# A change to a kernel

A Trainium2 kernel in raw Bass. Each change is traced through the code before it is run; then its result is given, and at the end why.

## The inputs

From the reference program:

~~~python
kernel_name = 'mk_prb_d1_jaxref_r4_92fa31'
~~~

The reference program's inputs, by name, type and shape:

~~~text
L0_attn_x: float32 [2, 1024, 512]
L0_attn_Wq: float32 [512, 512]
L0_attn_Wk: float32 [512, 512]
L0_attn_Wv: float32 [512, 512]
L0_attn_Wo: float32 [512, 512]
L0_ffn_router_weight: float32 [8, 512]
L0_ffn_e_score_correction_bias: float32 [8]
L0_ffn_gate_w: float32 [8, 352, 512]
L0_ffn_up_w: float32 [8, 352, 512]
L0_ffn_down_w: float32 [8, 512, 352]
L0_ffn_shared_gate_w: float32 [704, 512]
L0_ffn_shared_up_w: float32 [704, 512]
L0_ffn_shared_down_w: float32 [512, 704]
~~~

## The kernel

This version passes the check below. Parts that the changes do not touch are left out, as marked.

~~~python
# ... lines 1 to 5 stand in the diff
BF16 = mybir.dt.bfloat16
I32 = mybir.dt.int32
ALU = mybir.AluOpType
ACT = mybir.ActivationFunctionType
AX = mybir.AxisListType
B, S, D = 2, 1024, 512
T = B * S
H, DK = 16, 32
P = 128
NT = T // P
KC = D // P
TBW = 512
NTB = T // TBW
E, F = 8, 352
NSH = 2
NST = (2 * T + E * (P - 1)) // P
NSLOT = NST * P
FCH = [(0, 128), (128, 128), (256, 96)]
NORM_SLOTS, YS = 4, 4
FIRST_AT = [1, 8]
ROW_SLOTS, GS = 8, 4
EPS = 1e-5
ORDER = [half * (D // P) + n for n in range(D // P) for half in range(2)]
# ... lines 29 to 34 stand in the diff
MASKED = -1e30
def wait(eng, sem, value):
    if not (isinstance(value, int) and value <= 0):
        eng.wait_ge(sem, value)
def pipeline(eng, count, unroll, stages, back=0):
    deepest = max(lag for lag, _ in stages)
    first = max(1, -(-(deepest + back) // unroll))
    last = count // unroll
    def step(i, c):
        for lag, stage in stages:
            turn, at = divmod(c - lag, unroll)
            if isinstance(i, int):
                if 0 <= unroll * (i + turn) + at < count:
                    stage(i + turn, at)
            else:
                stage(i + turn, at)
    for i in range(min(first, last)):
        for c in range(unroll):
            step(i, c)
    if last > first:
        with eng.Fori(first, last) as i:
            for c in range(unroll):
                step(i, c)
    for c in range(count - unroll * last + deepest):
        step(last + c // unroll, c % unroll)
def moe_attention_kernel(nc, x, wqk, wv, wo, router, bias, gate, up, down, sgate, sup, sdown, out):
    qk_hi = nc.dram_tensor("qk_hi", [2 * D, T], F32, kind="Internal").ap()
    qk_lo = nc.dram_tensor("qk_lo", [2 * D, T], F32, kind="Internal").ap()
    v_dram = nc.dram_tensor("v_rows", [P, NT, H, 2 * DK], F32, kind="Internal").ap()
# ... lines 64 to 70 stand in the diff
        slot_of = ctx.enter_context(nc.sbuf_tensor("slot_of", [P, NT, 2], I32))
        entry = ctx.enter_context(nc.sbuf_tensor("entry", [P, NT, 2, 2], F32))
        slot_table = ctx.enter_context(nc.sbuf_tensor("slot_table", [P, NST, 2], F32))
        expert_of = ctx.enter_context(nc.sbuf_tensor("expert_of", [P, NST], I32))
        work = ctx.enter_context(nc.sbuf_tensor("work", [P, NT, D], F32))
        r_hi = ctx.enter_context(nc.sbuf_tensor("r_hi", [P, KC, E], F32R))
        r_lo = ctx.enter_context(nc.sbuf_tensor("r_lo", [P, KC, E], F32R))
        def counters(name, n):
            return [ctx.enter_context(nc.semaphore(f"{name}{k}")) for k in range(n)]
        w_loaded = counters("w_loaded", W_SLOTS)
        head_loaded = counters("head_loaded", HEAD_SLOTS)
# ... lines 82 to 84 left out
        qk_stored = counters("qk_stored", 2)
        (xt_stored,) = counters("xt_stored", 1)
        y_stored = counters("y_stored", YS)
        (experts_ready,) = counters("experts_ready", 1)
# ... lines 89 to 103 stand in the diff
                    blocks_ctx.enter_context(nc.sbuf_tensor(f"xt{n}", [P, 2, KC, TBW], F32R))
# ... lines 105 to 110 stand in the diff
                project_phase(nc, wqk, r_hi, r_lo, bias, xt, w_raw, w_loaded, ident, chosen, weight,
# ... lines 112 to 127 stand in the diff
    def sbuf(name, shape, dt=F32):
        return ctx.enter_context(nc.sbuf_tensor(name, shape, dt))
    def psum(name, shape):
        return ctx.enter_context(nc.psum_tensor(name, shape, F32))
# ... lines 132 to 137 stand in the diff
    c, (h, b) = g % HEAD_SLOTS, head_of(g)
    cols = slice(b * S, (b + 1) * S)
    for n, (q_src, k_src) in enumerate(((qk_hi, qk_hi), (qk_hi, qk_lo), (qk_lo, qk_hi))):
        at = slice(n * DK, (n + 1) * DK)
        eng.dma_start(qs[at, c, :].bitcast(F32), q_src[h * DK:(h + 1) * DK, cols]
                      ).then_inc(head_loaded[c], 16)
        eng.dma_start(ks[at, c, :].bitcast(F32), k_src[D + h * DK:D + (h + 1) * DK, cols]
                      ).then_inc(head_loaded[c], 16)
def wait_head_stored(eng, g, qk_stored):
    h, n = head_of(g)[0], len(qk_stored)
    for chunk in (h * DK // P, (D + h * DK) // P):
        at = ORDER.index(chunk)
        eng.wait_ge(qk_stored[at % n], 32 * (at // n + 1))
def row_numbers(slot_table, j):
    return bass.IndirectOffsetOnAxis(slot_table[:, j, 0:1].bitcast(I32), 0)
def load_expert(eng, e, gate, up, down, gu_sb, d_sb, expert_loaded):
# ... lines 154 to 157 left out
    at = len(FCH) * e
    eng.dma_start(d_sb[:, at:at + 2, :], down[e, 0:2 * P, :].rearrange("(k p) d -> p k d", p=P)
                  ).then_inc(loaded, 16)
    eng.dma_start(d_sb[0:FCH[-1][1], at + 2, :], down[e, 2 * P:F, :]).then_inc(loaded, 16)
def norm_phase(nc, x, wv, wqk, xt, w_raw, w_loaded, ident, v_dram, xn_dram, out, work, v_stored,
               xn_stored, zeros_stored, router, r_hi, r_lo, passed):
    with ExitStack() as ctx:
        sbuf, psum, sem = allocator(nc, ctx)
        U = NORM_SLOTS
# ... lines 167 to 205 left out
        with nc.Block() as block:
            @block.sync
            def _(sp):
                def load(i, c):
# ... lines 210 to 245 left out
            def _(dve):
# ... lines 247 to 259 left out
                def invert(i, c):
                    t = U * i + c
                    wait(dve, std_ready, t + 1)
                    nc.vector.reciprocal(rstd[:, c:c + 1], std[:, c:c + 1]).then_inc(rstd_ready, 1)
# ... lines 264 to 271 left out
                def lo(i, c):
# ... lines 273 to 299 left out
            def _(act):
# ... lines 301 to 311 left out
                def hi(i, c):
# ... lines 313 to 351 left out
def project_phase(nc, wqk, r_hi, r_lo, bias, xt, w_raw, w_loaded, ident, chosen, weight, earlier_of,
                  count_of, shared_w, sgate, sup, sdown, qk_hi, qk_lo, qs, ks, head_loaded, work,
                  norm_stored, zeros_stored, qk_stored, xt_dram, xt_stored, slot_table, slots_dram):
    with ExitStack() as ctx:
        sbuf, psum, sem = allocator(nc, ctx)
        U = 2
        CH = 2 * D // P
        w_hi = sbuf("w_hi", [P, U, KC, P], F32R)
        w_lo = sbuf("w_lo", [P, U, KC, P], F32R)
# ... lines 361 to 406 left out
        with nc.Block() as block:
# ... lines 408 to 481 left out
            def _(pe):
# ... lines 483 to 497 left out
                def multiply(i, c):
# ... lines 499 to 532 left out
            def _(pool):
# ... lines 534 to 585 left out
                hi, lo = shared_w[2]
                for n, part in ((2, (slice(0, P), slice(0, 2))), (3, (slice(0, w), slice(2, 3)))):
                    at = (*part, slice(0, D))
# ... lines 589 to 593 left out
            def _(dve):
# ... lines 595 to 599 left out
                def evacuate(i, c):
# ... lines 601 to 603 left out
                    for n in range(NTB):
                        cols = slice(n * TBW, (n + 1) * TBW)
                        wait(dve, q_hi_ready, NTB * t + n + 1)
                        nc.vector.tensor_tensor(stage_lo[:, c, cols], ps_q[n][:, :],
                                                stage_hi[:, c, cols].bitcast(F32),
                                                ALU.subtract).then_inc(q_lo_ready, 1)
# ... lines 610 to 631 left out
                pipeline(dve, CH, U, [(0, split), (1, evacuate), (0, weigh), (0, take_ranks)],
                         back=CH)
def fill_counts(cost, total, first, last, each):
    low, high = 0.0, 10000.0
    for _ in range(60):
        mid = (low + high) / 2
        if sum(max(0.0, mid - cost[c]) / each for c in range(first, last)) < total:
            low = mid
# ... lines 640 to 642 left out
    for c in range(first, last):
        want += max(0.0, high - cost[c]) / each
        counts[c] = min(total, round(want)) - done
# ... lines 646 to 659 stand in the diff
              (1, 0), (1, 6), (1, 1), (1, 5), (1, 2), (1, 7), (1, 3), (1, 4)]
    PIECES = [(t, k0, min(TBW, P * (t + 1) - k0)) for t, k0 in (
        (6, 0), (5, 0), (6, TBW), (7, 0), (7, TBW), (2, 0), (4, 0), (3, 0), (1, 0), (0, 0),
        (4, TBW), (5, TBW))]
    AHEAD = 2 * NB
# ... lines 665 to 674 stand in the diff
    DIAGONAL = [n for n, (qb, kt) in enumerate(BLOCKS) if kt >= 4 * qb]
    def span(n):
        qb, kt = BLOCKS[n]
# ... lines 678 to 681 left out
    NF = len(FCH)
    UNITS = NSH * NTB
    GROUP = 3 * KC
    UP_END = [2 * GROUP * (k + 1) for k in range(NF)]
# ... lines 686 to 700 left out
    def step_of(unit, m):
        return next(s for s in range(ALL) if FILLED[s + 1] > PER_UNIT * unit + m)
# ... lines 703 to 708 left out
    HIDDEN_AT, HIDDEN_HI_AT, HIDDEN_LO_AT = [chunks_at(2 * GROUP, lag) for lag in (1, 2, 3)]
    ADD_AT = {}
    for n in range(4 * UNITS):
# ... lines 712 to 717 stand in the diff
    BASE_AT = {0: 0, **{s + 4: unit + 1 for s, unit in STORE_AT.items() if unit + 1 < UNITS}}
    RAW_AT = {NB: 0, **{s + 2: ks[0] + 1 for s, ks in SPLIT_AT.items() if ks[0] + 1 < NF}}
    DOWN_RAW_AT = {2 * NB + 4 * k: k for k in range(NF)}
    TABLE_AT = STEPS // 2
    with ExitStack() as ctx:
        sbuf, psum, sem = allocator(nc, ctx)
# ... lines 724 to 728 left out
        row_stage = sbuf("row_stage", [QT, HS, P], F32R)
        NP, NPH, NPL = 4, 6, 5
        NM = 2
        prob = sbuf("prob", [P, NP, TBW])
# ... lines 733 to 740 stand in the diff
        d_raw = sbuf("d_raw", [P, NF, D])
        tanh = sbuf("tanh", [P, TBW])
        gated = sbuf("gated", [P, TBW])
        hid = sbuf("hid", [P, TBW])
# ... lines 745 to 755 left out
        before = sbuf("before", [P, NT, E])
# ... lines 757 to 776 left out
        lo_dve = sem("lo_dve")
# ... lines 778 to 788 stand in the diff
        gated_ready = sem("gated_ready")
# ... lines 790 to 801 left out
        d_lo_ready = sem("d_lo_ready")
# ... lines 803 to 808 stand in the diff
                    if 0 <= s - lag < STEPS:
                        stage(s - lag)
        with nc.Block() as block:
            @block.sync
            def _(sp):
# ... lines 814 to 818 left out
                def load_values(g):
                    c, (h, b) = g % V_SLOTS, head_of(g)
                    wait(sp, pv_done, NB * (g - V_SLOTS + 1))
                    sp.dma_start(vs[:, c, :, 0:2 * DK].bitcast(F32),
                                 v_dram[:, b * QT:(b + 1) * QT, h, :]).then_inc(values_loaded[c], 16)
                def place_output(s):
                    if s % NB not in ENDS:
                        return
                    g, half = s // NB, BLOCKS[s % NB][0]
                    (h, b), n = head_of(g), g % QUAD
                    at = slice(n * DK, (n + 1) * DK)
                    if g == 0 and half == 0:
                        for stored in qk_stored:
# ... lines 832 to 855 stand in the diff
                                 ).then_inc(xt_loaded, 16)
# ... lines 857 to 870 left out
                def load_gate_up(k):
                    f0, w = FCH[k]
                    wait(sp, gu_lo_ready, 2 * k)
                    for n, src in enumerate((sgate, sup)):
                        sp.dma_start(gu_raw[:, n, :, 0:w], src[1, :, :, f0:f0 + w]
                                     ).then_inc(gu_raw_loaded, 16)
# ... lines 877 to 882 stand in the diff
                    if s < V_SLOTS:
                        load_values(s)
                    if s % NB == NB // 2 and V_SLOTS <= s // NB - 1 < HEADS:
# ... lines 886 to 893 stand in the diff
                        store_acc(STORE_AT[s])
# ... lines 895 to 905 left out
                sp.wait_ge(acc_stored, 64 * UNITS)
                sp.wait_ge(table_loaded, 16)
            @block.gpsimd
            def _(pool):
# ... lines 910 to 1034 left out
                def lo(s):
# ... lines 1036 to 1050 left out
            def _(act):
# ... lines 1052 to 1076 left out
                def hi(s):
# ... lines 1078 to 1080 left out
                    nc.scalar.activation(prob_hi[:, s % NPH, 0:w], prob[:, s % NP, 0:w],
                                         ACT.Copy).then_inc(hi_ready, 1)
                def copy_o(s):
                    if s % NB not in ENDS:
# ... lines 1085 to 1091 stand in the diff
                    for n in TANH_AT.get(s, ()):
                        w = FCH[n % NF][1]
# ... lines 1094 to 1097 left out
                def hidden_hi(s):
                    for n in HIDDEN_HI_AT.get(s, ()):
                        w = FCH[n % NF][1]
                        act.wait_ge(hid_ready, n + 1)
# ... lines 1102 to 1107 stand in the diff
                        act.wait_ge(up_done, NF * LAST + k + 1)
                        act.wait_ge(gu_raw_loaded, 32 * (k + 1))
                        for n, w_hi in enumerate((sg_hi, su_hi)):
                            nc.scalar.activation(w_hi[:, :, f0:f0 + w], gu_raw[:, n, :, 0:w],
                                                 ACT.Copy).then_inc(gu_hi_ready, 1)
                    for k in DOWN_SPLIT_AT.get(s, ()):
                        f0, w = FCH[k]
                        act.wait_ge(y_done, 4 * (LAST + 1))
                        act.wait_ge(d_raw_loaded, 16 * (k + 1))
                        nc.scalar.activation(sd_hi[0:w, k, :], d_raw[0:w, k, :],
                                             ACT.Copy).then_inc(d_hi_ready, 1)
                for s in range(ALL):
                    for lag, stage in ((COPY, copy_o), (EXP, exp), (ROW + 1, row), (HI, hi),
                                       (ROW + 6, load_row)):
                        if 0 <= s - lag < STEPS:
                            stage(s - lag)
# ... lines 1124 to 1129 stand in the diff
                    g, c = s // NB, s // NB % HS
                    t, k0, w = PIECES[s % NB]
# ... lines 1132 to 1136 left out
                    if k0 + w == P * (t + 1):
                        nc.vector.tensor_tensor_reduce(
                            ps_m[s % NM][:, 0:w], ps_m[s % NM][:, 0:w], causal[:, TBW - w:], 1.0, MASKED,
                            ALU.add, ALU.max, maxima[:, c, t:t + 1]).then_inc(m_read, 1)
# ... lines 1141 to 1148 left out
                def lo(s):
# ... lines 1150 to 1153 left out
                    dve.wait_ge(hi_ready, s + 1)
                    wait(dve, pv_done, s - NPL + 1)
# ... lines 1156 to 1180 stand in the diff
                        dve.wait_ge(tanh_ready, n + 1)
                        wait(dve, hid_ready, n)
                        nc.vector.scalar_tensor_tensor(gated[0:w, :], tanh[0:w, :], 1.0,
                                                       ps_f[0][0:w, :], ALU.add,
                                                       ALU.mult).then_inc(gated_ready, 1)
                def hidden(s):
                    for n in HIDDEN_AT.get(s, ()):
                        w = FCH[n % NF][1]
                        dve.wait_ge(up_done, n + 1)
                        dve.wait_ge(gated_ready, n + 1)
                        wait(dve, hid_lo_ready, n)
                        nc.vector.scalar_tensor_tensor(hid[0:w, :], gated[0:w, :], 0.5,
                                                       ps_f[1][0:w, :], ALU.mult,
                                                       ALU.mult).then_inc(hid_ready, 1)
                def hidden_lo(s):
                    for n in HIDDEN_LO_AT.get(s, ()):
                        w = FCH[n % NF][1]
                        dve.wait_ge(hid_hi_ready, n + 1)
                        nc.vector.tensor_tensor(hid_lo[0:w, n % NF, :], hid[0:w, :],
                                                hid_hi[0:w, n % NF, :].bitcast(F32),
                                                ALU.subtract).then_inc(hid_lo_ready, 1)
                def add(s):
                    for n in ADD_AT.get(s, ()):
                        unit, q = divmod(n, 4)
                        dve.wait_ge(y_done, n + 1)
# ... lines 1206 to 1211 stand in the diff
                        for n, (w_hi, w_lo) in enumerate(((sg_hi, sg_lo), (su_hi, su_lo))):
                            dve.wait_ge(gu_hi_ready, 2 * k + n + 1)
                            nc.vector.tensor_tensor(w_lo[:, :, f0:f0 + w], gu_raw[:, n, :, 0:w],
                                                    w_hi[:, :, f0:f0 + w].bitcast(F32),
                                                    ALU.subtract).then_inc(gu_lo_ready, 1)
                    for k in DOWN_SPLIT_AT.get(s - 1, ()):
                        f0, w = FCH[k]
                        dve.wait_ge(d_hi_ready, k + 1)
                        nc.vector.tensor_tensor(sd_lo[0:w, k, :], d_raw[0:w, k, :],
                                                sd_hi[0:w, k, :].bitcast(F32),
                                                ALU.subtract).then_inc(d_lo_ready, 1)
                for s in range(ALL):
                    gate(s)
# ... lines 1225 to 1235 stand in the diff
                    g, c = s // NB, s // NB % HS
                    t, k0, w = PIECES[s % NB]
                    if s % NB == 0:
                        pe.wait_ge(head_loaded[c], 96 * (g // HS + 1))
# ... lines 1240 to 1243 left out
                def turn_row(s):
# ... lines 1245 to 1249 left out
                    nc.tensor.transpose(ps_row[0:QT, :], maxima[:, c, 0:QT],
                                        ident[:, :]).then_inc(row_turned, 1)
# ... lines 1252 to 1288 left out
                def gate_or_up(unit, m):
                    k, r = divmod(m, 2 * GROUP)
                    part, j = divmod(r, GROUP)
# ... lines 1292 to 1302 left out
                    w_hi, w_lo = ((sg_hi, sg_lo), (su_hi, su_lo))[part]
# ... lines 1304 to 1309 left out
                def down(unit, m):
# ... lines 1311 to 1318 left out
                    if term == 0 and k == 0:
                        if unit == LAST + 1 and q == 0:
                            pe.wait_ge(d_lo_ready, NF)
                        if q < 2:
                            pe.wait_ge((gated_ready, hid_ready)[q], NF * (unit + 1))
                        else:
                            pe.wait_ge(y_added, 4 * unit + q - 1)
                    if term == 0 and q == 0:
                        pe.wait_ge(hid_lo_ready, NF * unit + k + 1)
# ... lines 1328 to 1341 left out
                for s in range(ALL):
# ... lines 1343 to 1347 left out
                    if 0 <= s - VALUE < STEPS:
                        value(s - VALUE)
                    if not starts:
                        shared(s)
# ... lines 1352 to 1388 stand in the diff
                    sp.dma_start(out[bass.ds(t * P, P), :], y_tile[:, c, :]).then_inc(y_stored[c], 16)
                def first_experts(i, c):
                    t = U * i + c
# ... lines 1392 to 1398 stand in the diff
                    pool.wait_ge(lo_ready, j + 1)
                    pool.sem_inc(passed, 1)
                    nc.gpsimd.indirect_dma_start(
                        attended[:, j, :], None, xn_dram,
                        row_numbers(slot_table, j)).then_inc(gathered[j], 16)
            @block.scalar
            def _(act):
# ... lines 1406 to 1419 stand in the diff
                    t = U * i + c
                    wait(dve, hi_ready, t + 1)
# ... lines 1422 to 1441 stand in the diff
                    t = U * i + c
                    wait(pe, lo_ready, t + 1)
# ... lines 1444 to 1458 stand in the diff
        U = ROW_SLOTS
        R = GS
        NF = len(FCH)
# ... lines 1462 to 1467 left out
        units = work[:, 3 * R:4 * R, :].rearrange("p a d -> p (a d)")
# ... lines 1469 to 1476 stand in the diff
        ps_h = psum("ps_ht", [P, NF, P])
        ps_y = [psum(f"ps_ry{n}", [P, D]) for n in range(2)]
# ... lines 1479 to 1495 left out
        with nc.Block() as block:
# ... lines 1497 to 1505 left out
            def _(pool):
                def gather(j):
                    pool.wait_ge(x_turned, j - R + 1)
                    pool.sem_inc(passed, 1)
                    nc.gpsimd.indirect_dma_start(
                        xg[:, j % R, :], None, xn_dram,
                        row_numbers(slot_table, j)).then_inc(gathered[j % R], 16)
# ... lines 1513 to 1529 left out
            def _(act):
# ... lines 1531 to 1554 left out
                pipeline(act, NST, U, [(0, turn_x), (0, first_chunks), (1, gate_unit), (0, last_chunk)],
                         back=R)
# ... lines 1557 to 1598 left out
            def _(pe):
# ... lines 1600 to 1627 left out
                def down(i, c):
# ... lines 1629 to 1640 left out
def kernel(L0_attn_x, L0_attn_Wq, L0_attn_Wk, L0_attn_Wv, L0_attn_Wo, L0_ffn_router_weight,
# ... lines 1642 to 1654 left out
    a = {k: np.asarray(v) for k, v in dict(
# ... lines 1656 to 1658 left out
        sd=L0_ffn_shared_down_w).items()}
# ... lines 1660 to 1681 left out
~~~

## The check

Each version is built for the chip and then run in the instruction-level simulator with its race detector on. The run must end, and the outputs must be finite and agree with the reference within bounds. A version can fail by a data race, a semaphore race, a deadlock, NaN or inf, wrong values, a read of memory that it has not written, or a refusal by the build. The simulator fills memory that was never written with NaN and refuses most reads of bytes that still belong to an earlier tile.

## Change 1, to the kernel above

~~~diff
--- before.py
+++ after.py
@@ -1,5 +1,6 @@
 import concourse.bass as bass
 from concourse import mybir
+from collections import namedtuple
 from contextlib import ExitStack
 F32 = mybir.dt.float32
 F32R = mybir.dt.float32r
@@ -29,6 +30,7 @@
 HEAD_SLOTS = 4
 V_SLOTS = 2
 QUAD = P // DK
+QT = S // P
 W_SLOTS = 4
 ROUTE_SCALE = 2.5
 SCALE = DK ** -0.5
@@ -64,7 +66,8 @@
     row_dram = nc.dram_tensor("max_rows", [2 * H, S], F32, kind="Internal").ap()
     xn_dram = nc.dram_tensor("xn_rows", [T + P, D], F32, kind="Internal").ap()
     slots_dram = nc.dram_tensor("slots", [NSLOT, 2], F32, kind="Internal").ap()
-    den_dram = nc.dram_tensor("sums", [2 * B * H, TBW], F32, kind="Internal").ap()
+    sums_dram, inv_dram = [nc.dram_tensor(name, [2 * B * H // QUAD, QUAD * TBW], F32, kind="Internal").ap()
+                           for name in ("sums", "inverses")]
     xt_dram = nc.dram_tensor("xt_blocks", [NTB, P, 2, KC, TBW], F32, kind="Internal").ap()
     with ExitStack() as ctx:
         ident = ctx.enter_context(nc.sbuf_tensor("ident", [P, P], F32))
@@ -89,15 +92,33 @@
         gathered = counters("gathered", GS)
         expert_loaded = counters("expert_loaded", len(FIRST_AT))
         (passed,) = counters("passed", 1)
+        o_placed, sums_saved, sums_loaded, inv_saved, inv_spread = [
+            counters(name, 2) for name in (
+                "o_placed", "sums_saved", "sums_loaded", "inv_saved", "inv_spread")]
+        inverted, o_summed, o_ready = [
+            counters(name, 1)[0] for name in ("inverted", "o_summed", "o_ready")]
+        finish_ctx = ctx.enter_context(ExitStack())
+        split_at = nc.sbuf_base
+        shared_w = [tuple(ctx.enter_context(nc.sbuf_tensor(name + part, [P, KC, F], F32R))
+                          for part in ("_hi", "_lo")) for name in ("sg", "su")]
+        split_end = nc.sbuf_base
+        wo_hi, wo_lo = [nc.alloc_sbuf_tensor_at(f"wo{part}", [P, KC, D], F32R,
+                                                offset=split_at + n * KC * D * 4)
+                        for n, part in enumerate(("_hi", "_lo"))]
+        out_hi = nc.alloc_sbuf_tensor_at("a_hi", [P, 2, KC, P], F32R, offset=split_at + 2 * KC * D * 4)
+        rw_hi, rw_lo = [nc.alloc_sbuf_tensor_at(f"rw{part}", [P, KC, 2 * F], F32R,
+                                                offset=split_at + n * 2 * KC * F * 4)
+                        for n, part in enumerate(("_hi", "_lo"))]
+        assert 2 * KC * D * 4 + 2 * KC * P * 4 <= split_end - split_at == 4 * KC * F * 4
         with ExitStack() as shared_ctx:
-            shared_w = [tuple(shared_ctx.enter_context(nc.sbuf_tensor(name + part, shape, F32R))
-                              for part in ("_hi", "_lo"))
-                        for name, shape in (("sg", [P, KC, F]), ("su", [P, KC, F]),
-                                            ("sd", [P, len(FCH), D]))]
+            shared_w.append(tuple(
+                shared_ctx.enter_context(nc.sbuf_tensor("sd" + part, [P, len(FCH), D], F32R))
+                for part in ("_hi", "_lo")))
             chosen, weight, earlier_of = [
                 shared_ctx.enter_context(nc.sbuf_tensor(name, [P, NT, E], F32))
                 for name in ("chosen", "weight", "earlier_of")]
             count_of = shared_ctx.enter_context(nc.sbuf_tensor("count_of", [P, 1, E], F32))
+            wo_raw = nc.alloc_sbuf_tensor_at("wo_raw", [P, KC, D], F32, offset=nc.sbuf_base)
             first_block = shared_ctx.enter_context(nc.sbuf_tensor("xt0", [P, 2, KC, TBW], F32R))
             with nc.sbuf_tensor("w_raw", [P, W_SLOTS, KC, P], F32) as w_raw, ExitStack() as blocks_ctx:
                 xt = [first_block] + [
@@ -105,6 +126,10 @@
                     for n in range(1, NTB)]
                 norm_phase(nc, x, wv, wqk, xt, w_raw, w_loaded, ident, v_dram, xn_dram, out, work,
                            v_stored, xn_stored, zeros_stored, router, r_hi, r_lo, passed)
+                second_half = Half(*[finish_ctx.enter_context(
+                    nc.sbuf_tensor(name, shape, F32, side="right"))
+                    for name, shape in (("o_low1", [P, 4, P]), ("o_inv1", [P, 4, P]),
+                                        ("sums1", [P, QUAD * TBW // P]))])
                 qs, ks = [shared_ctx.enter_context(
                     nc.sbuf_tensor(name, [P, HEAD_SLOTS, S], F32R, side="right"))
                     for name in ("qs", "ks")]
@@ -112,16 +137,22 @@
                               earlier_of, count_of, shared_w, sgate, sup, sdown, qk_hi, qk_lo, qs,
                               ks, head_loaded, work, v_stored + xn_stored, zeros_stored, qk_stored,
                               xt_dram, xt_stored, slot_table, slots_dram)
-            attend_phase(nc, x, ident, qk_hi, qk_lo, qs, ks, head_loaded, v_dram, row_dram, den_dram, xt_dram,
-                         first_block, shared_w, sgate, sup, sdown, chosen, weight, earlier_of,
+            halves = [Half(*[shared_ctx.enter_context(nc.sbuf_tensor(name, shape, F32))
+                             for name, shape in (("o_low0", [P, 4, P]), ("o_inv0", [P, 4, P]),
+                                                 ("sums0", [P, QUAD * TBW // P]))]), second_half]
+            finish = Finish(nc, work, halves, sums_dram, inv_dram, o_placed, sums_saved, sums_loaded,
+                            inverted, inv_saved, inv_spread, o_summed, o_ready)
+            attend_phase(nc, x, ident, qk_hi, qk_lo, qs, ks, head_loaded, v_dram, row_dram, sums_dram, halves, finish, xt_dram,
+                         first_block, wo, wo_raw, wo_hi, wo_lo, shared_w, sgate, sup, sdown, chosen, weight, earlier_of,
                          count_of, slot_of, entry, slot_table, expert_of, slots_dram, out, work,
                          qk_stored, xt_stored)
         with nc.sbuf_tensor("gu_sb", [P, E * KC, 2 * F], F32) as gu_sb, \
                 nc.sbuf_tensor("d_sb", [P, E * len(FCH), D], F32) as d_sb, \
                 nc.sbuf_tensor("y_tile", [P, YS, D], F32) as y_tile:
-            out_phase(nc, wo, gate, up, down, ident, work, gu_sb, d_sb, out, y_tile, y_stored,
+            out_phase(nc, finish, wo_hi, wo_lo, out_hi, gate, up, down, ident, work, gu_sb, d_sb, out, y_tile, y_stored,
                       slot_table, xn_dram, gathered, passed, expert_loaded)
-            routed_phase(nc, gate, up, down, ident, gu_sb, d_sb, slot_table, expert_of, xn_dram,
+            finish_ctx.close()
+            routed_phase(nc, gate, up, down, ident, rw_hi, rw_lo, gu_sb, d_sb, slot_table, expert_of, xn_dram,
                          work, out, y_stored, gathered, passed, expert_loaded,
                          experts_ready)
 def allocator(nc, ctx):
@@ -132,6 +163,48 @@
     def sem(name):
         return ctx.enter_context(nc.semaphore(name))
     return sbuf, psum, sem
+Half = namedtuple("Half", "low inverse sums")
+class Finish:
+    def __init__(self, nc, attended, halves, sums_dram, inv_dram, o_placed, sums_saved, sums_loaded,
+                 inverted, inv_saved, inv_spread, o_summed, o_ready):
+        self.nc, self.halves, self.sums_dram, self.inv_dram = nc, halves, sums_dram, inv_dram
+        self.attended = attended.rearrange("p t (k q) -> p t k q", k=KC)
+        self.o_placed, self.sums_saved, self.sums_loaded = o_placed, sums_saved, sums_loaded
+        self.inverted, self.inv_saved, self.inv_spread = inverted, inv_saved, inv_spread
+        self.o_summed, self.o_ready = o_summed, o_ready
+    def place_of(self, k):
+        (h, b), half = head_of(k // 2 * QUAD), k % 2
+        return self.attended[:, b * QT + 4 * half:b * QT + 4 * half + 4, h // QUAD, :]
+    def load_sums(self, sp, k):
+        sp.wait_ge(self.sums_saved[k % 2], 16 * QUAD * (k // 2 + 1))
+        sp.dma_start(self.halves[k % 2].sums[:, :],
+                     self.sums_dram[k:k + 1, :].rearrange("a (p n) -> (a p) n", p=P)
+                     ).then_inc(self.sums_loaded[k % 2], 16)
+    def invert(self, dve, k):
+        dve.wait_ge(self.sums_loaded[k % 2], 16 * (k // 2 + 1))
+        sums = self.halves[k % 2].sums
+        self.nc.vector.reciprocal(sums[:, :], sums[:, :]).then_inc(self.inverted, 1)
+    def save_inverses(self, sp, k):
+        sp.wait_ge(self.inverted, k + 1)
+        sp.dma_start(self.inv_dram[k:k + 1, :].rearrange("a (p n) -> (a p) n", p=P),
+                     self.halves[k % 2].sums[:, :]).then_inc(self.inv_saved[k % 2], 16)
+    def spread_inverses(self, sp, k):
+        sp.wait_ge(self.inv_saved[k % 2], 16 * (k // 2 + 1))
+        for n in range(QUAD):
+            sp.dma_start(self.halves[k % 2].inverse[n * DK:(n + 1) * DK].rearrange("p a q -> p (a q)"),
+                         self.inv_dram[k:k + 1, n * TBW:(n + 1) * TBW].broadcast_to([DK, TBW])
+                         ).then_inc(self.inv_spread[k % 2], 16)
+    def sum_outputs(self, dve, k):
+        dve.wait_ge(self.o_placed[k % 2], 32 * QUAD * (k // 2 + 1))
+        of = self.place_of(k)
+        self.nc.vector.tensor_tensor(of, of, self.halves[k % 2].low[:, :, :], ALU.add
+                                     ).then_inc(self.o_summed, 1)
+    def normalize(self, dve, k):
+        dve.wait_ge(self.o_summed, k + 1)
+        dve.wait_ge(self.inv_spread[k % 2], 16 * QUAD * (k // 2 + 1))
+        of = self.place_of(k)
+        self.nc.vector.tensor_tensor(of, of, self.halves[k % 2].inverse[:, :, :], ALU.mult
+                                     ).then_inc(self.o_ready, 1)
 def head_of(g):
     return QUAD * (g // (QUAD * B)) + g % QUAD, g // QUAD % B
 def load_head(eng, g, qk_hi, qk_lo, qs, ks, head_loaded):
@@ -646,14 +719,14 @@
         done += counts[c]
     counts[last - 1] += total - done
     return counts
-def attend_phase(nc, x, ident, qk_hi, qk_lo, qs, ks, head_loaded, v_dram, row_dram, den_dram, xt_dram, xt,
+def attend_phase(nc, x, ident, qk_hi, qk_lo, qs, ks, head_loaded, v_dram, row_dram, sums_dram, halves, finish, xt_dram, xt,
+                 wo, wo_raw, wo_hi, wo_lo,
                  shared_w, sgate, sup, sdown, chosen, weight, earlier_of, count_of, slot_of, entry,
                  slot_table, expert_of, slots_dram, out, attended, qk_stored, xt_stored):
     HS = HEAD_SLOTS
     NB = 12
     HEADS = B * H
     STEPS = HEADS * NB
-    QT = S // P
     ROWS = 3 * DK
     VW = 2 * DK + 2
     BLOCKS = [(0, 0), (0, 2), (0, 1), (0, 3),
@@ -665,10 +738,10 @@
     LO_DVE = [4, 8]
     LO_POOL = [n for n in range(NB) if n not in LO_DVE]
     EXP, HI, LO, VALUE = AHEAD, AHEAD + 1, AHEAD + 2, AHEAD + 6
-    COPY, PLACE, SPREAD, NORM = VALUE + 1, VALUE + 2, VALUE + 4, VALUE + 6
+    COPY, PLACE = VALUE + 1, VALUE + 2
+    SUMS, INVERT, SAVE, SPREAD, SUM, NORM = [VALUE + n for n in (4, 6, 7, 9, 10, 11)]
     ROW = NB + 2
-    DEEPEST = NORM + 1
-    ALL = STEPS + DEEPEST + 8
+    ALL = STEPS + VALUE + 4
     STARTS = [min(n for n in range(NB) if BLOCKS[n][0] == half) for half in range(2)]
     ENDS = [max(n for n in range(NB) if BLOCKS[n][0] == half) for half in range(2)]
     assert all(BLOCKS[n][1] == 0 for n in STARTS) and ENDS == [3, NB - 1]
@@ -712,6 +785,8 @@
         ADD_AT.setdefault(step_of(n // 4, Y_END[n % 4] - 1) + 1, []).append(n)
     LAST = NTB - 1
     SPLIT_AT = {step_of(LAST, UP_END[k] - 1) + 2: [k] for k in range(NF)}
+    WO_AT = step_of(UNITS - 1, UP_END[-1] - 1) + 2
+    WO_SPLIT_AT = {WO_AT + 8 + 2 * k: k for k in range(KC)}
     DOWN_SPLIT_AT = {step_of(LAST, PER_UNIT - 1) + 2 + 4 * k: [k] for k in range(NF)}
     XT_AT = {step_of(unit - 1, UP_END[-1] - 1) + 1: unit for unit in range(1, UNITS)}
     STORE_AT = {step_of(unit, PER_UNIT - 1) + 2: unit for unit in range(UNITS)}
@@ -733,8 +808,6 @@
         prob_hi = sbuf("prob_hi", [P, NPH, TBW], F32R)
         prob_lo = sbuf("prob_lo", [P, NPL, TBW], F32R)
         o_copy = sbuf("o_copy", [VW, 2, TBW])
-        o_low = sbuf("o_low", [P, 2, 4, P])
-        o_den = sbuf("o_den", [P, 2, 4, P])
         attended = attended.rearrange("p t (k q) -> p t k q", k=KC)
         (sg_hi, sg_lo), (su_hi, su_lo), (sd_hi, sd_lo) = shared_w
         gu_raw = sbuf("gu_raw", [P, 2, KC, P])
@@ -778,11 +851,10 @@
         lo_pool = sem("lo_pool")
         pv_done = sem("pv_done")
         o_copied = sem("o_copied")
-        o_placed = [sem(f"o_placed{n}") for n in range(2)]
-        den_saved = sem("den_saved")
-        normalizing = sem("normalizing")
-        o_ready = sem("o_ready")
         xt_loaded = sem("xt_loaded")
+        wo_loaded = sem("wo_loaded")
+        wo_hi_ready = sem("wo_hi_ready")
+        wo_lo_ready = sem("wo_lo_ready")
         gate_done = sem("gate_done")
         up_done = sem("up_done")
         tanh_ready = sem("tanh_ready")
@@ -803,6 +875,10 @@
         placing = sem("placing")
         entries_stored = sem("entries_stored")
         table_loaded = sem("table_loaded")
+        def finished(s):
+            return (0 <= s < STEPS - 1 and s % NB in ENDS and s // NB % QUAD == QUAD - 1)
+        def quad_half(s):
+            return 2 * (s // NB // QUAD) + BLOCKS[s % NB][0]
         def steps(stages):
             for s in range(ALL):
                 for lag, stage in stages:
@@ -832,24 +908,15 @@
                             sp.wait_ge(stored, 32 * (2 * D // P // len(qk_stored)))
                     sp.wait_ge(o_copied, 2 * g + half + 1)
                     if n == 0:
-                        wait(sp, o_ready, 2 * (g // QUAD - 1) + half + 1)
+                        wait(sp, finish.o_ready, 2 * (g // QUAD - 1) + half + 1)
                     tiles = slice(b * QT + 4 * half, b * QT + 4 * half + 4)
                     for into, rows in ((attended[at, tiles, h // QUAD, :], slice(0, DK)),
-                                       (o_low[at, half], slice(DK, 2 * DK))):
+                                       (halves[half].low[at], slice(DK, 2 * DK))):
                         sp.dma_start(into, o_copy[rows, half, :].rearrange("p (a q) -> p a q", a=4)
-                                     ).then_inc(o_placed[half], 16)
-                    o = 2 * g + half
-                    sp.dma_start(den_dram[o:o + 1, :], o_copy[2 * DK:2 * DK + 1, half, :]
-                                 ).then_inc(den_saved, 16)
-                def spread_sums(s):
-                    if s % NB not in ENDS:
-                        return
-                    g, half = s // NB, BLOCKS[s % NB][0]
-                    n, o = g % QUAD, 2 * g + half
-                    sp.wait_ge(den_saved, 16 * (o + 1))
-                    sp.dma_start(o_den[n * DK:(n + 1) * DK, half].rearrange("p a q -> p (a q)"),
-                                 den_dram[o:o + 1, :].broadcast_to([DK, TBW])
-                                 ).then_inc(o_placed[half], 16)
+                                     ).then_inc(finish.o_placed[half], 16)
+                    k = 2 * (g // QUAD) + half
+                    sp.dma_start(sums_dram[k:k + 1, n * TBW:(n + 1) * TBW],
+                                 o_copy[2 * DK:2 * DK + 1, half, :]).then_inc(finish.sums_saved[half], 16)
                 def load_xt(unit):
                     wait(sp, up_done, NF * unit)
                     sp.dma_start(xt[:, :, :, :].bitcast(F32), xt_dram[unit % NTB]
@@ -877,6 +944,9 @@
                 def load_shared_down(k):
                     f0, w = FCH[k]
                     sp.dma_start(d_raw[0:w, k, :], sdown[1, f0:f0 + w, :]).then_inc(d_raw_loaded, 16)
+                def load_wo():
+                    sp.wait_ge(up_done, NF * UNITS)
+                    sp.dma_start(wo_raw[:, :, :], wo).then_inc(wo_loaded, 16)
                 for s in range(ALL):
                     if s % NB == 0 and HS <= s // NB + 1 < HEADS:
                         next_head(s // NB + 1)
@@ -886,8 +956,12 @@
                         load_values(s // NB - 1)
                     if 0 <= s - PLACE < STEPS:
                         place_output(s - PLACE)
-                    if 0 <= s - SPREAD < STEPS:
-                        spread_sums(s - SPREAD)
+                    for lag, stage in ((SUMS, finish.load_sums), (SAVE, finish.save_inverses),
+                                       (SPREAD, finish.spread_inverses)):
+                        if finished(s - lag):
+                            stage(sp, quad_half(s - lag))
+                    if s == WO_AT:
+                        load_wo()
                     if s in XT_AT:
                         load_xt(XT_AT[s])
                     if s in STORE_AT:
@@ -1085,7 +1159,8 @@
                         return
                     g, half = s // NB, BLOCKS[s % NB][0]
                     act.wait_ge(pv_done, s + 1)
-                    wait(act, o_placed[half], 48 * g)
+                    wait(act, finish.o_placed[half], 32 * g)
+                    wait(act, finish.sums_saved[half], 16 * g)
                     nc.scalar.activation(o_copy[:, half, :], ps_o[0:VW, :],
                                          ACT.Copy).then_inc(o_copied, 1)
                 def gate_tanh(s):
@@ -1102,6 +1177,13 @@
                         wait(act, y_done, 4 * (n // NF))
                         nc.scalar.activation(hid_hi[0:w, n % NF, :], hid[0:w, :],
                                              ACT.Copy).then_inc(hid_hi_ready, 1)
+                def split_wo(s):
+                    if s in WO_SPLIT_AT:
+                        k = WO_SPLIT_AT[s]
+                        act.wait_ge(up_done, NF * UNITS)
+                        act.wait_ge(wo_loaded, 16)
+                        nc.scalar.activation(wo_hi[:, k, :], wo_raw[:, k, :],
+                                             ACT.Copy).then_inc(wo_hi_ready, 1)
                 def split_shared(s):
                     for k in SPLIT_AT.get(s, ()):
                         f0, w = FCH[k]
@@ -1124,6 +1206,7 @@
                     gate_tanh(s)
                     hidden_hi(s)
                     split_shared(s)
+                    split_wo(s)
             @block.vector
             def _(dve):
                 def maximum(s):
@@ -1156,25 +1239,6 @@
                     nc.vector.tensor_tensor(prob_lo[:, s % NPL, 0:w], prob[:, s % NP, 0:w],
                                             prob_hi[:, s % NPH, 0:w].bitcast(F32),
                                             ALU.subtract).then_inc(lo_dve, 1)
-                def finished(s):
-                    return s % NB in ENDS and s // NB % QUAD == QUAD - 1
-                def sum_outputs(s):
-                    if not finished(s):
-                        return
-                    g, half = s // NB, BLOCKS[s % NB][0]
-                    h, b = head_of(g)
-                    of = attended[:, b * QT + 4 * half:b * QT + 4 * half + 4, h // QUAD, :]
-                    dve.wait_ge(o_placed[half], 48 * (g + 1))
-                    nc.vector.tensor_tensor(of, of, o_low[:, half], ALU.add).then_inc(normalizing, 1)
-                    nc.vector.reciprocal(o_den[:, half], o_den[:, half]).then_inc(normalizing, 1)
-                def normalize(s):
-                    if not finished(s):
-                        return
-                    g, half = s // NB, BLOCKS[s % NB][0]
-                    h, b = head_of(g)
-                    of = attended[:, b * QT + 4 * half:b * QT + 4 * half + 4, h // QUAD, :]
-                    dve.wait_ge(normalizing, 2 * (2 * (g // QUAD) + half + 1))
-                    nc.vector.tensor_tensor(of, of, o_den[:, half], ALU.mult).then_inc(o_ready, 1)
                 def gate(s):
                     for n in GATE_AT.get(s, ()):
                         w = FCH[n % NF][1]
@@ -1206,6 +1270,13 @@
                         dve.wait_ge(base_loaded, 64 * (unit + 1))
                         nc.vector.tensor_tensor(y_acc[:, q, :], ps_f[q % 2][:, :], y_acc[:, q, :],
                                                 ALU.add).then_inc(y_added, 1)
+                def split_wo(s):
+                    if s - 1 in WO_SPLIT_AT:
+                        k = WO_SPLIT_AT[s - 1]
+                        dve.wait_ge(wo_hi_ready, k + 1)
+                        nc.vector.tensor_tensor(wo_lo[:, k, :], wo_raw[:, k, :],
+                                                wo_hi[:, k, :].bitcast(F32),
+                                                ALU.subtract).then_inc(wo_lo_ready, 1)
                 def split_shared(s):
                     for k in SPLIT_AT.get(s - 1, ()):
                         f0, w = FCH[k]
@@ -1225,11 +1296,15 @@
                     hidden(s)
                     hidden_lo(s)
                     add(s)
-                    for lag, stage in ((0, maximum), (LO, lo), (NORM, sum_outputs),
-                                       (NORM + 1, normalize)):
+                    for lag, stage in ((0, maximum), (LO, lo)):
                         if 0 <= s - lag < STEPS:
                             stage(s - lag)
+                    for lag, stage in ((INVERT, finish.invert), (SUM, finish.sum_outputs),
+                                       (NORM, finish.normalize)):
+                        if finished(s - lag):
+                            stage(dve, quad_half(s - lag))
                     split_shared(s)
+                    split_wo(s)
             @block.tensor
             def _(pe):
                 def maximum(s):
@@ -1352,37 +1427,38 @@
                     for lag, stage in ((0, maximum), (ROW, turn_row)):
                         if 0 <= s - lag < STEPS:
                             stage(s - lag)
-def out_phase(nc, wo, gate, up, down, ident, attended, gu_sb, d_sb, out, y_tile, y_stored,
+def out_phase(nc, finish, wo_hi, wo_lo, out_hi, gate, up, down, ident, attended, gu_sb, d_sb, out, y_tile, y_stored,
               slot_table, xn_dram, gathered, passed, expert_loaded):
     with ExitStack() as ctx:
         sbuf, psum, sem = allocator(nc, ctx)
         U = YS
         R = 2
-        wo_raw = d_sb[:, E * len(FCH) - KC:, :]
-        wo_hi = sbuf("wo_hi", [P, KC, D], F32R)
-        wo_lo = sbuf("wo_lo", [P, KC, D], F32R)
-        a_hi = sbuf("a_hi", [P, R, KC, P], F32R)
+        a_hi = out_hi
         a_lo = sbuf("a_lo", [P, R, KC, P], F32R)
         ps_y = [psum(f"ps_ay{n}", [P, D]) for n in range(R)]
         x_loaded = [sem(f"xr_loaded{n}") for n in range(U)]
-        wo_loaded = [sem(f"wo_loaded{k}") for k in range(KC)]
-        wo_hi_ready = sem("wo_hi_ready")
-        wo_lo_ready = sem("wo_lo_ready")
         hi_ready = sem("a_hi_ready")
         lo_ready = sem("a_lo_ready")
         y_done = sem("a_y_done")
         added = sem("a_added")
+        LAST = 2 * B * H // QUAD - 1
         def tile_of(t):
             return attended[:, bass.ds(t, 1), :].rearrange("p a (k q) -> p (a k) q", k=KC)
         with nc.Block() as block:
             @block.sync
             def _(sp):
-                for k in range(KC):
-                    sp.dma_start(wo_raw[:, k, :], wo[:, k, :]).then_inc(wo_loaded[k], 16)
                 def load(i, c):
                     t = U * i + c
                     wait(sp, y_stored[c], 16 * i)
                     sp.dma_start(y_tile[:, c, :], out[bass.ds(t * P, P), :]).then_inc(x_loaded[c], 16)
+                def last_outputs(i, c):
+                    t = U * i + c
+                    if t == 0:
+                        finish.load_sums(sp, LAST)
+                    if t == 1:
+                        finish.save_inverses(sp, LAST)
+                    if t == 2:
+                        finish.spread_inverses(sp, LAST)
                 def store(i, c):
                     t = U * i + c
                     wait(sp, added, t + 1)
@@ -1392,7 +1468,7 @@
                     if isinstance(t, int) and t in FIRST_AT:
                         e = FIRST_AT.index(t)
                         load_expert(sp, e, gate, up, down, gu_sb, d_sb, expert_loaded)
-                pipeline(sp, NT, U, [(0, load), (0, first_experts), (2, store)], back=NT)
+                pipeline(sp, NT, U, [(0, load), (0, last_outputs), (0, first_experts), (2, store)], back=NT)
             @block.gpsimd
             def _(pool):
                 for j in range(GS):
@@ -1406,14 +1482,10 @@
                 def hi(i, c):
                     t = U * i + c
                     wait(act, y_done, t - R + 1)
+                    if t == NT - 4:
+                        act.wait_ge(finish.o_ready, LAST + 1)
                     nc.scalar.activation(a_hi[:, c % R], tile_of(t), ACT.Copy).then_inc(hi_ready, 1)
-                def split_wo(i, c):
-                    if isinstance(i, int) and i == 0 and c == 0:
-                        for k in range(KC):
-                            act.wait_ge(wo_loaded[k], 16)
-                            nc.scalar.activation(wo_hi[:, k, :], wo_raw[:, k, :],
-                                                 ACT.Copy).then_inc(wo_hi_ready, 1)
-                pipeline(act, NT, U, [(0, hi), (0, split_wo)])
+                pipeline(act, NT, U, [(0, hi)], back=NT)
             @block.vector
             def _(dve):
                 def lo(i, c):
@@ -1422,20 +1494,21 @@
                     nc.vector.tensor_tensor(a_lo[:, c % R], tile_of(t),
                                             a_hi[:, c % R].bitcast(F32),
                                             ALU.subtract).then_inc(lo_ready, 1)
+                def last_outputs(i, c):
+                    t = U * i + c
+                    if t == 1:
+                        finish.invert(dve, LAST)
+                    if t == 5:
+                        finish.sum_outputs(dve, LAST)
+                    if t == 6:
+                        finish.normalize(dve, LAST)
                 def add(i, c):
                     t = U * i + c
                     wait(dve, y_done, t + 1)
                     wait(dve, x_loaded[c], 16 * (i + 1))
                     nc.vector.tensor_tensor(y_tile[:, c, :], ps_y[c % R][:, :], y_tile[:, c, :],
                                             ALU.add).then_inc(added, 1)
-                def split_wo(i, c):
-                    if isinstance(i, int) and i == 0 and c == 0:
-                        for k in range(KC):
-                            dve.wait_ge(wo_hi_ready, k + 1)
-                            nc.vector.tensor_tensor(wo_lo[:, k, :], wo_raw[:, k, :],
-                                                    wo_hi[:, k, :].bitcast(F32),
-                                                    ALU.subtract).then_inc(wo_lo_ready, 1)
-                pipeline(dve, NT, U, [(0, lo), (0, split_wo), (1, add)])
+                pipeline(dve, NT, U, [(0, lo), (0, last_outputs), (1, add)], back=NT)
             @block.tensor
             def _(pe):
                 def multiply(i, c):
@@ -1444,15 +1517,13 @@
                     wait(pe, added, t - R + 1)
                     n = 0
                     for k in range(KC):
-                        if isinstance(i, int) and i == 0 and c == 0:
-                            pe.wait_ge(wo_lo_ready, k + 1)
                         for a, b in ((a_hi, wo_hi), (a_hi, wo_lo), (a_lo, wo_hi)):
                             last = nc.tensor.matmul(ps_y[c % R][:, :], a[:, c % R, k, :], b[:, k, :],
                                                     start=(n == 0), stop=(n == 3 * KC - 1))
                             n += 1
                     last.then_inc(y_done, 1)
-                pipeline(pe, NT, U, [(0, multiply)])
-def routed_phase(nc, gate, up, down, ident, gu_sb, d_sb, slot_table, expert_of, xn_dram, work, out,
+                pipeline(pe, NT, U, [(0, multiply)], back=NT)
+def routed_phase(nc, gate, up, down, ident, rw_hi, rw_lo, gu_sb, d_sb, slot_table, expert_of, xn_dram, work, out,
                  y_stored, gathered, passed, expert_loaded, experts_ready):
     with ExitStack() as ctx:
         sbuf, psum, sem = allocator(nc, ctx)
@@ -1469,8 +1540,7 @@
         silu, hid = [units[:, n * HR * F:(n + 1) * HR * F].rearrange("p (u f) -> p u f", u=HR)
                      for n in range(2)]
         hid_t = work[:, 2 * R:2 * R + HR, 0:NF * P].rearrange("p u (k t) -> p u k t", k=NF)
-        w_hi = sbuf("rw_hi", [P, KC, 2 * F], F32R)
-        w_lo = sbuf("rw_lo", [P, KC, 2 * F], F32R)
+        w_hi, w_lo = rw_hi, rw_lo
         ps_t = psum("ps_xt", [P, KC, P])
         ps_g = [psum(f"ps_rg{n}", [P, TBW]) for n in range(2)]
         ps_u = [psum(f"ps_ru{n}", [P, TBW]) for n in range(2)]
~~~

### Trace

1. Hunks in order.
   - Import namedtuple; `QT` becomes global.
   - `den_dram` becomes `sums_dram` and `inv_dram`, each [16, 2048].
   - New global semaphores: five pairs and three singles. sg/su move to the outer stack. `wo_hi`, `wo_lo`, `out_hi`, `rw_hi`, `rw_lo` alias them; `wo_raw` aliases `xt0`.
   - `second_half` goes on the right side; `halves[0]` goes in `shared_ctx`.
   - Class `Finish`. New lags; `ALL` shrinks.
   - `WO_AT`, `WO_SPLIT_AT`; `place_output` and the finish stages in attend.
   - `split_wo` moves from out to attend. `last_outputs` in out. `back=NT` in the out pipelines. Routed uses `rw_*`.

2. Aliased bytes. sg/su span 4·4·352·4 = 22528. `wo_hi` takes 0..8192, `wo_lo` 8192..16384, `out_hi` 16384..20480. `rw_*` take 11264 each, 22528 in all. The assert's 20480 ≤ 22528 holds. The weights are dead for `rw_*` when routed starts, since that is a later Block.

3. May `wo_raw` overwrite `xt0` in attend? It takes 8192 of 16384 bytes, at the `nc.sbuf_base` taken just before `first_block`. `load_wo` waits `up_done >= NF*UNITS` = 12, the last up group of the last unit; the remaining down matmuls read hidden and sd. `split_wo` on ACT repeats that wait before writing over sg, and DVE's `wo_lo` write follows `wo_hi_ready`. Ordered.

4. Are the WO steps always reached? `WO_AT` + 14 on ACT and + 15 on DVE must be below `ALL`. AHEAD = 24, VALUE = 30, STEPS = 384, so ALL = 418. `WO_AT` is set by `FILLED`, whose computation is left out. 36 down products remain after the last up; at about 432/418 per step that is over 30 steps. A denser tail could shorten it, and the printed lines do not show it. This stays a residual risk.

5. Other lags. The last block s = 383: copy at 414, place at 415. `finished` excludes s = 383, leaving k = 15. The last included end is s = 375 (k = 14): sums 409, invert 411, save 412, spread 414, sum 415, normalize 416. All are below 418.

6. Counts in the first quad, half 0. Each head adds 32 to `o_placed[0]` and 16 to `sums_saved[0]`. ACT's copy for g waits 32g and 16g. After g = 3 the sums are 128 and 64, matching `32*QUAD*1` and `16*QUAD*1`. Load gives 16, invert 1, save 16, spread 4·16 = 64 = `16*QUAD`. For k = 2 every wait doubles. g = 4 waits `o_ready` 1 for half 0 and 2 for half 1; DVE normalizes in k order, so these match.

7. Can a later increment meet an earlier wait? The next quad's first place waits `o_ready`, which follows the sum (o_placed), the inverse chain (sums_saved) and the spread. So no foreign increment is in flight on those pairs.

8. Reuse of Half tiles. `low`: the next place waits `o_ready`. `sums`: SP waited `inv_saved` in `spread_inverses` before the next `load_sums`. `inverse`: the next spread is behind a place that waited `o_ready`. The in-place reciprocal waits `sums_loaded`, and save waits `inverted`. DRAM rows differ per k, and the reads follow full completion counts, which the Trainium skill's DMA page asks for between dependent DMAs.

9. Cycles in attend? SP's save at step x waits on DVE's invert at x−1, whose load SP issued at x−3. SP's place for the next quad comes at end+44, after spread at end+39 and DVE's normalize at end+41. `load_values` and heads are issued steps ahead. No cycle.

10. Shapes. A row of 2048 becomes [128, 16]; the inverse of column n·512+j returns to flat position n·512+j, and the spread reads `n*TBW:(n+1)*TBW` into 32 partitions. `place_of(15)`: h = 12, b = 1, tiles 12..15, column block 3. Same places as before. Both operands start at partition 0.

11. Last quad-half across the Blocks. k = 15 uses `second_half`, which lives in `finish_ctx` until out ends; `halves[0]` dies with `shared_ctx` but has no pending user. The last place DMAs still read `o_copy` when attend ends, as SP's end waits name only `acc_stored` and `table_loaded`. Who reuses those bytes? gu_sb starts near 56.9 KB; out loads experts 0 and 1, up to about 79.4 KB, and d_sb parts from 147 KB. Attend's tensors start near 91.3 KB, and `o_copy` follows at least 32768 bytes of others, around 124 to 140 KB: only later experts touch it, and DVE's `sum_outputs` wait for 1024 on `o_placed[1]` and SP's `load_sums` wait for 512 on `sums_saved[1]` come before. No overlap in flight.

12. Out trips. `back=NT` gives first ≥ 4 = last, so all t are integers and `t ==` tests work. SP t=0 loads sums, DVE t=1 inverts, SP t=1 saves, t=2 spreads, then `store(0)` waits for `added` 1, issued by DVE at its step 1 after invert. DVE t=5 sums, t=6 normalizes. ACT t=12 waits `o_ready` 16. DVE reached 6 long before, so no cycle. Tiles 0..11 are complete on entry (k = 14 done at 416).

13. Removed waits: `wo_loaded[k]`, ACT's and DVE's split waits and PE's `wo_lo_ready`. The split now ends in attend's Block, and the Block boundary stands between it and PE's reads; other tensors cross phases the same way.

14. Space in out, bytes: 512+128+256+312+156+32768+128+128 = 34388; +22528 = 56916; gu_sb 90112, d_sb 49152, y_tile 8192 → 204372; `second_half` 2048+2048+64 = 4160 → 208532; `a_lo` 4096 → 212628. The SBUF page of the Trainium skill gives 224−16 KiB, about 208 KiB (about 212,800 bytes), so about 200 bytes remain; rounding 312 and 156 up takes about 12. Small builder constants are not shown. Routed runs after `finish_ctx.close()`, so its size is unchanged. Attend grows by 128 bytes and project by 4160; their totals cannot be formed.

15. Stack order on the right: second_half, then qs/ks. qs/ks leave with `shared_ctx` first, `finish_ctx` later. The order holds.

16. No fault found. The riskiest access is the wo split over the live sg/su and xt0 bytes, closed by `act.wait_ge(up_done, NF * UNITS)` and the same wait in `load_wo`. The residual risks are a refusal for space and the tail schedule of step 4. The forecast is a pass.

Verdict before the run: it passes the check (chance of passing: 77 in 100).

### Result

The version passed the check. It also gave the right result on a Trainium2 chip.

## Why change 1 passed

A near version failed with a semaphore race:

~~~text
SemaphoreRace: Activation (I-4036) waits for semaphore $134 sums_saved0 >= 16, which can be met by SP (I-1904) (incremented it to 16) and also by SP (I-1917) (incremented it to 32): on hardware the wait may pass after either.
~~~

From that version to this one (the hunks that bear on the fault; 3 others are left out):

~~~diff
--- before.py
+++ after.py
@@ -93,8 +93,9 @@
         expert_loaded = counters("expert_loaded", len(FIRST_AT))
         (passed,) = counters("passed", 1)
-        o_placed = counters("o_placed", 2)
-        sums_saved, sums_loaded, inverted, inv_saved, inv_spread, o_summed, o_ready = [
-            counters(name, 1)[0] for name in (
-                "sums_saved", "sums_loaded", "inverted", "inv_saved", "inv_spread", "o_summed", "o_ready")]
+        o_placed, sums_saved, sums_loaded, inv_saved, inv_spread = [
+            counters(name, 2) for name in (
+                "o_placed", "sums_saved", "sums_loaded", "inv_saved", "inv_spread")]
+        inverted, o_summed, o_ready = [
+            counters(name, 1)[0] for name in ("inverted", "o_summed", "o_ready")]
         finish_ctx = ctx.enter_context(ExitStack())
         split_at = nc.sbuf_base
@@ -916,5 +917,5 @@
                     k = 2 * (g // QUAD) + half
                     sp.dma_start(sums_dram[k:k + 1, n * TBW:(n + 1) * TBW],
-                                 o_copy[2 * DK:2 * DK + 1, half, :]).then_inc(finish.sums_saved, 16)
+                                 o_copy[2 * DK:2 * DK + 1, half, :]).then_inc(finish.sums_saved[half], 16)
                 def load_xt(unit):
                     wait(sp, up_done, NF * unit)
@@ -1160,5 +1161,5 @@
                     act.wait_ge(pv_done, s + 1)
                     wait(act, finish.o_placed[half], 32 * g)
-                    wait(act, finish.sums_saved, 16 * (2 * g + half - 1))
+                    wait(act, finish.sums_saved[half], 16 * g)
                     nc.scalar.activation(o_copy[:, half, :], ps_o[0:VW, :],
                                          ACT.Copy).then_inc(o_copied, 1)
~~~

The weak point is reuse of `o_copy`. SP sends its row `2 * DK` to `sums_dram` by DMA, and ACT overwrites that half one head later. The `o_placed` wait covers only the other two DMAs. `wait(act, finish.sums_saved[half], 16 * g)` covers this one. With one counter per half, the next increment of that half must pass SP's `sp.wait_ge(o_copied, 2 * g + half + 1)`, which needs that same ACT copy. So no other increment of the counter is in flight.

The near version had one counter for both halves and waited `16 * (2 * g + half - 1)`. At g=1, half 0 this is 16. SP had already issued head 0's half-0 DMA (to 16) and could have issued its half-1 DMA (to 32) before the copy. The message names the ACT wait and two SP increments; that they are these two DMAs is likely. The half-1 DMA's increments could fill the count and release ACT while the half-0 row was still being read. The rule is in the message and on the Trainium skill's DMA page: engines finish independently, so a semaphore shared by two in-flight DMAs does not show which one landed.

The last half-quad (k = 15) crosses into the out phase on the same counters as the earlier ones, those of half 1 and the single ones, and `act.wait_ge(finish.o_ready, LAST + 1)` guards tiles 12 to 15.

The trace in hindsight. The forecast was right. Step 6 recorded the deciding ACT wait, but step 7 argued only across quads and left out the within-quad closure by `o_copied`; step 16 ranked another access riskiest.

False: step 3, "`NF*UNITS` = 12": NF is 3 and UNITS is 8, so 24. Step 4, "432/418 per step": `UP_END[-1]` is 72, so up to there alone eight units hold 576 products; the "over 30 steps" falls with it. Step 6, "For k = 2 every wait doubles": `inverted` and `o_summed` go from 1 to 3.

Steps 4, 11 and 14 rested partly on left-out lines. The result settles that the build finds space and that the wo split gives right values.

To carry over. When DMAs from two buffer halves are counted for reuse of each half, check whether both can be in flight at a wait; use a counter per half, and find the line that holds back that half's next increment until the waiter has passed or the increments it counts have been made.
